# A change to a kernel

A Trainium2 kernel in raw Bass. Each change is traced through the code before it is run; then its result is given, and at the end why.

## The inputs

From the reference program:

~~~python
kernel_name = 'mk_xattn_ffn_d2_seqx_r4_72b4b3'
~~~

The reference program's inputs, by name, type and shape:

~~~text
x: float32 [8, 256, 256]
ctx_1024: float32 [8, 256, 256]
fside_Bx16xSxS2_0: float32 [8, 16, 256, 256]
mask_Bx1xSxS2_ik1: int32 [8, 1, 256, 256]
L0_xattn_W: float32 [256, 256]
L0_xattn_b: float32 [256]
L0_ffn_weight: float32 [256, 256]
L1_xattn_Wq: float32 [256, 256]
L1_xattn_Wk: float32 [256, 256]
L1_xattn_Wv: float32 [256, 256]
L1_xattn_Wo: float32 [256, 256]
L1_xattn_W1: float32 [1024, 256]
L1_xattn_b1: float32 [1024]
L1_xattn_W2: float32 [256, 1024]
L1_xattn_b2: float32 [256]
L1_xattn_g1: float32 [256]
L1_xattn_be1: float32 [256]
L1_xattn_g2: float32 [256]
L1_xattn_be2: float32 [256]
L1_ffn_Wr: float32 [256, 8]
L1_ffn_W1: float32 [8, 256, 1024]
L1_ffn_b1: float32 [8, 1024]
L1_ffn_W2: float32 [8, 1024, 256]
L1_ffn_b2: float32 [8, 256]
~~~

## The kernel

This version passes the check below. Parts that the changes do not touch are left out, as marked.

~~~python
from contextlib import ExitStack
from collections import namedtuple
import numpy as np
import concourse.bass as bass
from concourse import mybir
ALU = mybir.AluOpType
ACT = mybir.ActivationFunctionType
AX_X = mybir.AxisListType.X
F32 = mybir.dt.float32
F32R = mybir.dt.float32r
BF16 = mybir.dt.bfloat16
I32 = mybir.dt.int32
U32 = mybir.dt.uint32
P = 128
NB, SEQ, D = 8, 256, 256
H, DK = 16, 16
QT = SEQ // P
DC = D // P
FF = 1024
FC = FF // P
NTILE = NB * QT
E = 8
CAP = max(4, -(-NB * SEQ * 2 // E))
ST = CAP // P
EPS = 1e-5
MASKED = -1e30
ROUND = 12582912.0
NBITS = 30
DIGIT = 3
ROUNDS = NBITS // DIGIT
CANDS = 2 ** DIGIT
A, C = "A", "C"
BATCHES = range(NB)
class Quad(namedtuple("Quad", "kind b w")):
    @property
    def c(self):
        return self.w // 2
    @property
    def par(self):
        return self.w % 2
def timetable():
    grid = {}
    for b in BATCHES:
        for w in range(4):
            grid[8 * (b - 1) + (w if b < 2 else 2 * w)] = Quad(A, b, w)
            grid[8 * (b + 1) + (1 + w if b > NB - 3 else 1 + 2 * w)] = Quad(C, b, w)
    return grid
GRID = timetable()
FIRST, LAST = -16, 8 * (NB + 3)
ORDER = [GRID[pos] for pos in sorted(GRID)]
PLACE = {q: pos for pos, q in GRID.items()}
NUMBER = {q: n for n, q in enumerate(ORDER)}
C_ORDER = [q for q in ORDER if q.kind == C]
C_NUMBER = {q: n for n, q in enumerate(C_ORDER)}
MAX_TILE = {(q, half): (2 * [p for p in ORDER if p.par == q.par].index(q) + half) % 3 for q in ORDER for half in range(2)}
CHUNKS = [(q.kind, q.b, q.c) for q in ORDER if q.par == 1]
CHUNK_NO = {k: n for n, k in enumerate(CHUNKS)}
BEFORE_PROBS = [0 if n < 4 else CHUNK_NO[ORDER[n - 4].kind, ORDER[n - 4].b, ORDER[n - 4].c] + 1 for n in range(len(ORDER))]
def values_place(kind, b, c):
    return PLACE[Quad(kind, b, 2 * c + 1)] + 1
def values_step(kind, b, c):
    return 2 * values_place(kind, b, c) + 1
def normalised_by(step):
    return sum(values_step(*k) <= step for k in CHUNKS)
def jobs_before(step, first):
    return sum(16 * b + first < step for b in BATCHES)
def wait(eng, sem, value):
    if value > 0:
        eng.wait_ge(sem, value)
def build(nc, a, out):
    with ExitStack() as ctx:
        def sb(name, shape, dt=F32):
            return ctx.enter_context(nc.sbuf_tensor(name, shape, dt))
        def psum(name, shape=(P, 512), dt=F32):
            return ctx.enter_context(nc.psum_tensor(name, list(shape), dt))
        def sem(name):
            return ctx.enter_context(nc.semaphore(name))
        normed_dram = nc.dram_tensor("normed_dram", [NB * SEQ, D], F32).ap()
# ... lines 79 to 90 left out
        ident = sb("ident", [P, P])
        ident_b = sb("ident_b", [P, P], BF16)
        half_neg = sb("half_neg", [P, QT])
        st6 = {k: sb(f"st6_{k}", [P, QT, 6]) for k in "ABCFGR"}
# ... lines 95 to 106 left out
        def lay(name, shape, dt=F32):
            return layer_memory.enter_context(nc.sbuf_tensor(name, shape, dt))
# ... lines 109 to 140 left out
        with ExitStack() as start_memory:
            def start(name, shape):
                return start_memory.enter_context(nc.sbuf_tensor(name, shape, F32))
# ... lines 144 to 162 left out
        kept = sb("kept", [P, CANDS, E])
        count = sb("count", [P, E])
        flag = sb("flag", [P, NTILE, CANDS - 1, E], BF16)
        above = sb("above", [P, NTILE, E], BF16)
# ... lines 167 to 195 left out
        ps_m = [psum(f"ps_m{i}") for i in range(2)]
# ... lines 197 to 213 left out
        S = {n: sem(n) for n in (
            "const_b", "const_done", "wb_step", "wb_T", "wb_copied", "mask_ready", "x_biased",
            "qa_T", "q_ready_a", "wa_out", "x1_ready", "hb_T", "hb_T_copied", "had_out", "q_step", "q_capped",
            "q_int_ready", "q_int_T", "q_int_T_copied", "tern_out", "yq_ready", "x2_ready",
# ... lines 218 to 225 left out
        def chunk_number(kind, b, c):
            return CHUNK_NO[kind, b, c]
        def quad_of(pos):
            return GRID.get(pos)
        def number(quad):
            return NUMBER[quad]
        def half_number(quad, half):
            return 2 * NUMBER[quad] + half
        def group(quad, half):
            return (PLACE[quad] - 1 + half) % 2
        def previous_half(step):
            pos, half = divmod(step - 1, 2)
            return quad_of(pos + 1), half
        def upto(b):
            return min(max(b + 1, 0), NB)
        def pe_transposes(bank, src, idn, last_sem):
            for c in range(DC):
                for t in range(QT):
                    ins = nc.tensor.matmul(bank[:, (c * QT + t) * P:(c * QT + t + 1) * P],
                                           src[:, t, c * P:(c + 1) * P], idn[:, :],
                                           start=True, stop=True, is_transpose=True)
            ins.then_inc(last_sem, 1)
        def pe_token_major(bank, actT, weight, last_sem):
            for t in range(QT):
                for c in range(DC):
                    ins = nc.tensor.matmul(bank[:, t * D:(t + 1) * D], actT[:, c, t * P:(t + 1) * P],
                                           weight[:, c, :], start=(c == 0), stop=(c == DC - 1))
            ins.then_inc(last_sem, 1)
        def pe_feature_major(bank, actT, weight, last_sem):
            for o in range(DC):
                for c in range(DC):
                    ins = nc.tensor.matmul(bank[:, o * SEQ:(o + 1) * SEQ], weight[:, c, o * P:(o + 1) * P],
                                           actT[:, c, :], start=(c == 0), stop=(c == DC - 1))
            ins.then_inc(last_sem, 1)
        def queries(q):
            return q_op[q.kind][q.b % 2][:, q.c, q.par, :]
        def keys(q):
            return (k_op_a if q.kind == A else k_op_c[q.b % 2])[:, q.c, q.par, :]
        def pe_wait_maximum(pe, q, half):
            wait(pe, max_taken, half_number(q, half))
            if half == 0:
                if q.w == 0:
                    pe.wait_ge(S["q_ready_a"] if q.kind == A else S["q_ready_c"], q.b + 1)
                    if q.kind == C:
                        pe.wait_ge(S["k_ready"], q.b + 1)
                if q.kind == A:
                    pe.wait_ge(ld[f"k_a{q.w}"], 16 * (q.b + 1))
                    pe.wait_ge(S["mask_ready"], q.b + 1)
        def pe_maximum_scores(q, j, qt):
            r = slice(32 * j, 32 * j + 32)
            return nc.tensor.matmul(row_scores[:, j % 2, qt * SEQ:(qt + 1) * SEQ], queries(q)[r, qt * P:(qt + 1) * P],
                                    keys(q)[r, :], start=(q.kind == C and qt == 0), stop=(qt == QT - 1))
        def pe_wait_scores(pe, q, half):
            n = number(q)
            if half == 0:
                before = ORDER[n - 1] if n else None
            else:
                before = q
            if before is not None and before.kind == A:
                pe.wait_ge(exp_done, 2 * number(before) + 2 - half)
            elif before is not None:
                pe.wait_ge(bias_added, 2 * C_NUMBER[before] + 2 - half)
        def pe_scores(q, j, kb):
            r = slice(32 * j, 32 * j + 32)
            return nc.tensor.matmul(key_scores[:, j % 2, kb * SEQ:(kb + 1) * SEQ], keys(q)[r, kb * P:(kb + 1) * P],
                                    queries(q)[r, :], start=(q.kind == C and kb == 0), stop=(kb == QT - 1))
        def pe_mask(bank, q, way):
            nc.tensor.matmul(bank, ident_b[:, :], mask_bf[:, q.b % 2, way, :], start=True, stop=False)
        def pe_round(pe, now, then, half):
            if then is not None:
                pe_wait_maximum(pe, then, half)
                if then.kind == A:
                    for n in range(2):
                        pe_mask(row_scores[:, n, :], then, 0)
            if now is not None:
                pe_wait_scores(pe, now, half)
                if now.kind == A:
                    for n in range(2):
                        pe_mask(key_scores[:, n, :], now, 1)
                pe.wait_ge(max_added, half_number(now, half) + 1)
            for t in range(QT):
                if then is not None:
                    for j in heads_of(group(then, half)):
                        ins_then = pe_maximum_scores(then, j, t)
                if now is not None:
                    for j in heads_of(group(now, half)):
                        ins_now = pe_scores(now, j, t)
            if then is not None:
                ins_then.then_inc(max_scores, 1)
            if now is not None:
                ins_now.then_inc(scores_ready, 1)
        def pe_maximum_rows(pe, q, half):
            n = half_number(q, half)
            pe.wait_ge(max_taken, n + 1)
            wait(pe, max_added, n)
            for qt in range(QT):
                ins = nc.tensor.matmul(ps_r[:, qt * P:(qt + 1) * P], row_max[q.par][MAX_TILE[q, half]][:, qt, :], ident[:, :],
                                       start=True, stop=True, is_transpose=True)
            ins.then_inc(max_rows, 1)
        def pe_values(pe, q):
            last = number(q)
            first = NUMBER[Quad(q.kind, q.b, q.w - 1)]
            bank, v = ps_v, v_op[q.kind]
            step = values_step(q.kind, q.b, q.c)
            pe.wait_ge(exp_done, 2 * last + 2)
            wait(pe, norm_done, chunk_number(q.kind, q.b, q.c))
            if q.kind == A:
                pe.wait_ge(ld["v_a"], 16 * (q.b + 1))
            else:
                pe.wait_ge(S["v_ready"], q.b + 1)
            wait(pe, S["x1_ready"], jobs_before(step, 2))
            wait(pe, S["y_ready"], jobs_before(step, 36))
            wait(pe, S["gelu_done"], jobs_before(step, 42) + jobs_before(step, 45))
            for what in ("values", "sums"):
                col = 0 if what == "values" else SEQ
                for par in range(2):
                    for kb in range(QT):
                        for j in range(4):
                            f = q.c * P + 32 * j
                            left = v[:, par, kb, f:f + 32] if what == "values" else ones_op[:, par, :]
                            ins = nc.tensor.matmul(bank[32 * j:32 * j + 32, col:col + SEQ], left,
                                                   probs[:, (first, last)[par] % 4, j, kb, :],
                                                   start=(par == 0 and kb == 0), stop=(par == 1 and kb == 1))
            ins.then_inc(pv_done, 1)
        def pe_f1(pe, f, n):
            bank = ps_m[1] if n % 2 == 0 else ps_v
            for hc in (2 * n, 2 * n + 1):
                for c in range(DC):
                    ins = nc.tensor.matmul(bank[:, (hc % 2) * SEQ:(hc % 2 + 1) * SEQ],
                                           w_1[:, c, hc * P:(hc + 1) * P], zT[:, c, :],
                                           start=(c == 0), stop=(c == DC - 1))
            ins.then_inc(S["f1_out"], 1)
        def pe_f2(pe, f, quarter):
            t, half = divmod(quarter, 2)
            for hc in range(half * FC // 2, (half + 1) * FC // 2):
                ins = nc.tensor.matmul(ps_m[1][:, t * D:(t + 1) * D], hidT[:, hc, t * P:(t + 1) * P],
                                       w_2[:, hc, :], start=(hc == 0), stop=(hc == FC - 1))
            if quarter == 3:
                ins.then_inc(S["f2_out"], 1)
        def pe_side(pe, i, s):
            p, r, v, f, o = i + 2, i, i - 1, i - 2, i - 3
            step = 16 * i + s
            if s in (0, 3, 5) and o in BATCHES:
                pe_f2(pe, o, {0: 1, 3: 2, 5: 3}[s])
            if s == 2 and r in BATCHES:
                wait(pe, S["gelu_done"], 2 * jobs_before(step, 45))
                wait(pe, S["y_ready"], jobs_before(step, 36))
                pe.wait_ge(norm_done, normalised_by(step))
                if r == 0:
                    pe.wait_ge(ld["w"], 16 * N_WEIGHTS)
                pe_token_major(ps_v, attnT[A], w_a, S["wa_out"])
            if s == 2 and p in BATCHES:
                pe.wait_ge(ln_done["A"], p + 1)
                wait(pe, S["q_ready_a"], p)
                wait(pe, S["q_ready_c"], upto(i - 1))
                if p >= 2:
                    pe.wait_ge(S["wb_copied"], 2)
                pe_transposes(ps_m[0], nrm["A"], ident, S["qa_T"])
            if s == 3 and i == -1:
                pe_start(pe)
            if s == 3 and v in BATCHES:
                pe.wait_ge(S["q_ready_a"], upto(p))
                pe.wait_ge(S["q_ready_c"], v + 1)
                pe_token_major(ps_m[0], ctxT_c, w_v, S["v_out"])
            if s == 4 and r in BATCHES:
                pe.wait_ge(ln_done["B"], r + 1)
                pe.wait_ge(S["q_ready_a"], upto(p))
                wait(pe, S["v_ready"], upto(v))
                pe_transposes(ps_m[0], nrm["B"], ident, S["hb_T"])
            if s == 4 and f in BATCHES:
                wait(pe, S["x1_ready"], jobs_before(step, 2))
                pe.wait_ge(norm_done, normalised_by(step))
                wait(pe, S["gelu_done"], 2 * jobs_before(step, 45))
                pe_token_major(ps_v, attnT[C], w_o, S["wo_out"])
            if s == 5 and r in BATCHES:
                pe.wait_ge(S["hb_T_copied"], r + 1)
                pe_token_major(ps_m[0], hbT, had, S["had_out"])
            if s == 7 and f in BATCHES:
                pe.wait_ge(ln_done["F"], f + 1)
                wait(pe, S["yf_ready"], f)
                pe_transposes(ps_m[1], nrm["F"], ident, S["z_T"])
            if s == 7 and r in BATCHES:
                pe.wait_ge(S["q_int_ready"], r + 1)
                for c in range(DC):
                    for t in range(QT):
                        ins = nc.tensor.matmul(ps_m0_bf16(c * QT + t), q_int[:, t, c * P:(c + 1) * P],
                                               ident_b[:, :], start=True, stop=True, is_transpose=True)
                ins.then_inc(S["q_int_T"], 1)
            if s == 8 and r in BATCHES:
                pe.wait_ge(S["q_int_T_copied"], r + 1)
                pe_token_major(ps_m[0], q_intT, w_b_ternT, S["tern_out"])
            if s == 8 and f in BATCHES:
                pe.wait_ge(S["z_T_copied"], f + 1)
                pe_f1(pe, f, 0)
            if s == 10 and f in BATCHES:
                wait(pe, norm_done, normalised_by(step))
                pe.wait_ge(S["y_ready"], f + 1)
                wait(pe, S["x1_ready"], jobs_before(step, 2))
                pe_f1(pe, f, 1)
            if s == 10 and r in BATCHES:
                pe.wait_ge(ld["ctxT_c"], 16 * (r + 1))
                pe.wait_ge(S["yq_ready"], r + 1)
                pe_feature_major(ps_m[0], ctxT_c, w_k, S["k_out"])
            if s == 11 and o in BATCHES:
                pe.wait_ge(ln_done["R"], o + 1)
                wait(pe, S["k_ready"], upto(r))
                wait(pe, S["v_ready"], upto(v))
                wait(pe, S["logit_ready"], o)
                pe_transposes(ps_m[0], nrm["R"], ident, S["xr_T"])
            if s == 12 and o in BATCHES:
                pe.wait_ge(S["xr_T_copied"], o + 1)
                for t in range(QT):
                    for c in range(DC):
                        ins = nc.tensor.matmul(ps_m[0][:, t * E:(t + 1) * E], xrT[:, c, t * P:(t + 1) * P],
                                               w_r[:, c, :], start=(c == 0), stop=(c == DC - 1))
                ins.then_inc(S["logit_out"], 1)
            if s == 12 and f in BATCHES:
                pe.wait_ge(S["gelu_done"], 2 * f + 1)
                pe_f1(pe, f, 2)
            if s == 13 and r in BATCHES:
                pe.wait_ge(ln_done["C"], r + 1)
                pe.wait_ge(S["k_ready"], r + 1)
                wait(pe, S["logit_ready"], upto(o))
                pe_transposes(ps_m[0], nrm_c[r % 2], ident, S["xc_T"])
            if s == 13 and f in BATCHES:
                wait(pe, norm_done, normalised_by(step))
                pe_f1(pe, f, 3)
            if s == 14 and r in BATCHES:
                pe.wait_ge(S["xc_T_copied"], r + 1)
                pe_feature_major(ps_m[0], xcT, w_q, S["q_out"])
            if s == 14 and f in BATCHES:
                pe.wait_ge(S["gelu_done"], 2 * f + 2)
                pe_f2(pe, f, 0)
        def ps_m0_bf16(i):
            return ps_m[0][:, 0:256].bitcast(BF16)[:, i * P:(i + 1) * P]
        def pe_layers(pe):
            for step in range(2 * FIRST, 2 * LAST):
                pos, half = divmod(step, 2)
                now, then, past = quad_of(pos), quad_of(pos + 1), quad_of(pos - 1)
                maximised, of_half = previous_half(step)
                if now is not None or then is not None:
                    pe_round(pe, now, then, half)
                if maximised is not None:
                    pe_maximum_rows(pe, maximised, of_half)
                if half == 1 and past is not None and past.par == 1:
                    pe_values(pe, past)
                pe_side(pe, *divmod(step, 16))
        def ve_take_maximum(ve, q, half):
            n = number(q)
            ve.wait_ge(max_scores, 2 * n + half + 1)
            first = DK * (1 - q.par)
            g = group(q, half)
            of = row_max[q.par][MAX_TILE[q, half]][:, :, :].rearrange("p t (j r) -> p j t r", j=4)[:, 2 * g:2 * g + 2, :, first]
            if q.kind == A:
                nc.vector.tensor_reduce(of, row_scores[:, :, :].rearrange("p j (t k) -> p j t k", t=QT), AX_X, ALU.max
                                        ).then_inc(max_taken, 1)
                return
            m = C_NUMBER[q]
            ve.wait_ge(ld[f"bias_q{m % 2}"], 16 * (m // 2 + 1))
            for j in range(2):
                for qt in range(QT):
                    ins = nc.vector.tensor_tensor_reduce(
                        row_scores[:, j, qt * SEQ:(qt + 1) * SEQ], row_scores[:, j, qt * SEQ:(qt + 1) * SEQ], bias_q[:, m % 2, 2 * g + j, qt, :],
                        1.0, -3.0e38, ALU.add, ALU.max, of[:, j, qt:qt + 1])
            ins.then_inc(max_taken, 1)
        def ve_add_maximum(ve, q, half):
            g = group(q, half)
            r = slice(64 * g, 64 * g + 64)
            ve.wait_ge(max_rows, half_number(q, half) + 1)
            nc.vector.tensor_tensor(queries(q)[r, :], ps_r[r, 0:SEQ], queries(q)[r, :], ALU.add).then_inc(max_added, 1)
        def heads_of(g):
            return range(2 * g, 2 * g + 2)
        def heads(q, half):
            return slice(2 * group(q, half), 2 * group(q, half) + 2)
        def ve_add_bias(ve, q, half):
            n, m = number(q), C_NUMBER[q]
            ve.wait_ge(scores_ready, 2 * n + half + 1)
            if half == 0:
                ve.wait_ge(ld[f"bias_k{m % 2}"], 16 * (m // 2 + 1))
                wait(ve, pv_done, BEFORE_PROBS[n])
            nc.vector.tensor_tensor(probs[:, n % 4, heads(q, half), :, :].rearrange("p j t q -> p j (t q)"), key_scores[:, :, :],
                                    bias_k[:, m % 2, heads(q, half), :, :].rearrange("p j t q -> p j (t q)"),
                                    ALU.add).then_inc(bias_added, 1)
        def ve_normalise(ve, q):
            n = chunk_number(q.kind, q.b, q.c)
            ve.wait_ge(pv_done, n + 1)
            if q.c == 0:
                wait(ve, S["wa_out"] if q.kind == A else S["wo_out"], q.b)
            nc.vector.reciprocal(attnT[q.kind][:, q.c, :], ps_v[:, SEQ:2 * SEQ]).then_inc(inv_ready, 1)
            ve.wait_ge(inv_ready, n + 1)
            nc.vector.tensor_tensor(attnT[q.kind][:, q.c, :], ps_v[:, 0:SEQ], attnT[q.kind][:, q.c, :],
                                    ALU.mult).then_inc(norm_done, 1)
        def ve_ln_stats(ve, k, b, src):
            for t in range(QT):
                ins = nc.vector.bn_stats(st6[k][:, t, :], src(t))
            ins.then_inc(ln_bn[k], 1)
            ve.wait_ge(ln_bn[k], b + 1)
            for t in range(QT):
                ins = nc.vector.bn_aggr(mv[k][:, t, :], st6[k][:, t, :])
            ins.then_inc(ln_stats[k], 1)
        def ve_ln_apply(ve, k, b, dst, src):
            ve.wait_ge(ln_rstd[k], b + 1)
            for t in range(QT):
                ins = nc.vector.tensor_scalar(dst[:, t, :], src(t), mv[k][:, t, 0:1], rstd[k][:, t:t + 1],
                                              ALU.subtract, ALU.mult)
            ins.then_inc(ln_done[k], 1)
        def xtile(b):
            return lambda t: x_all[:, 2 * b + t, :]
        def xpair(b):
            return x_all[:, 2 * b:2 * b + 2, :]
        def ve_side(ve, i, s):
            p, r, f, o = i + 2, i, i - 2, i - 3
            if s == 0 and p in BATCHES:
                ve.wait_ge(ld["x0" if p == 0 else "x1" if p == 1 else "x"], 16)
                ve_ln_stats(ve, "A", p, xtile(p))
            if s == 1 and p in BATCHES:
                wait(ve, S["qa_T"], p)
                wait(ve, S["z_T"], p - 4)
                ve_ln_apply(ve, "A", p, nrm["A"], xtile(p))
            if s == 4 and i == -2:
                ve_start(ve)
            if s == 2 and r in BATCHES:
                ve.wait_ge(S["wa_out"], r + 1)
                ve.wait_ge(S["x_biased"], r + 1)
                nc.vector.tensor_tensor(xpair(r), ps_v[:, :].rearrange("p (t d) -> p t d", t=QT),
                                        xpair(r), ALU.add).then_inc(S["x1_ready"], 1)
                ve.wait_ge(S["x1_ready"], r + 1)
                ve_ln_stats(ve, "B", r, xtile(r))
            if s == 3 and r in BATCHES:
                wait(ve, S["hb_T"], r)
                wait(ve, S["x3_ready"], r - 3)
                ve_ln_apply(ve, "B", r, nrm["B"], xtile(r))
            if s == 4 and f in BATCHES:
                ve.wait_ge(S["wo_out"], f + 1)
                wait(ve, ln_done["G"], f - 1)
                nc.vector.tensor_tensor(y_attn[f % 2][:, :, :], ps_v[:, :].rearrange("p (t d) -> p t d", t=QT),
                                        nrm_c[f % 2][:, :, :], ALU.add).then_inc(S["y_ready"], 1)
                ve.wait_ge(S["y_ready"], f + 1)
                ve_ln_stats(ve, "F", f, lambda t: y_attn[f % 2][:, t, :])
            if s == 5 and f in BATCHES:
                wait(ve, S["z_T"], f)
                wait(ve, S["qa_T"], min(p + 1, NB))
                ve_ln_apply(ve, "F", f, nrm["F"], lambda t: y_attn[f % 2][:, t, :])
            if s == 6 and o in BATCHES:
                ve.wait_ge(S["f2_out"], o + 1)
                ve.wait_ge(S["yb_ready"], o + 1)
                nc.vector.tensor_tensor(y_attn[o % 2][:, :, :], ps_m[1][:, :].rearrange("p (t d) -> p t d", t=QT),
                                        y_attn[o % 2][:, :, :], ALU.add).then_inc(S["yf_ready"], 1)
                ve.wait_ge(S["yf_ready"], o + 1)
                ve_ln_stats(ve, "G", o, lambda t: y_attn[o % 2][:, t, :])
            if s == 5 and r in BATCHES:
                ve.wait_ge(S["had_out"], r + 1)
                nc.vector.tensor_reduce(q_amax[:, :], ps_m[0][:, :].rearrange("p (t d) -> p t d", t=QT), AX_X,
                                        ALU.max, apply_absolute_value=True).then_inc(S["q_step"], 1)
                ve.wait_ge(S["q_step"], r * 4 + 1)
                nc.vector.tensor_scalar(q_scale[:, :], q_amax[:, :], 1e-5, 1.0 / 7.0,
                                        ALU.max, ALU.mult).then_inc(S["q_step"], 1)
                ve.wait_ge(S["q_step"], r * 4 + 2)
                nc.vector.reciprocal(q_inv[:, :], q_scale[:, :]).then_inc(S["q_step"], 1)
                ve.wait_ge(S["q_step"], r * 4 + 3)
                wait(ve, S["x2_ready"], r)
                for t in range(QT):
                    ins = nc.vector.tensor_scalar(q_rnd[:, t, :], ps_m[0][:, t * D:(t + 1) * D], q_inv[:, t:t + 1],
                                                  ROUND, ALU.mult, ALU.add)
                ins.then_inc(S["q_step"], 1)
            if s == 6 and r in BATCHES:
                ve.wait_ge(S["q_step"], r * 4 + 4)
                nc.vector.tensor_scalar(q_rnd[:, :, :], q_rnd[:, :, :], -ROUND, 7.0,
                                        ALU.add, ALU.min).then_inc(S["q_capped"], 1)
                ve.wait_ge(S["q_capped"], r + 1)
                wait(ve, S["q_int_T"], r)
                nc.vector.tensor_scalar(q_int[:, :, :], q_rnd[:, :, :], -8.0, None,
                                        ALU.max).then_inc(S["q_int_ready"], 1)
            if s == 7 and o in BATCHES:
                wait(ve, S["x3_ready"], o)
                wait(ve, S["hb_T"], min(r + 1, NB))
                ve_ln_apply(ve, "G", o, nrm["G"], lambda t: y_attn[o % 2][:, t, :])
            if s == 9 and o in BATCHES:
                ve.wait_ge(S["x3_ready"], o + 1)
                ve_ln_stats(ve, "R", o, xtile(o))
            if s == 8 and r in BATCHES:
                ve.wait_ge(S["tern_out"], r + 1)
                for t in range(QT):
                    ins = nc.vector.scalar_tensor_tensor(q_rnd[:, t, :], ps_m[0][:, t * D:(t + 1) * D],
                                                         q_scale[:, t:t + 1], w_b_row[:, :], ALU.mult, ALU.mult)
                ins.then_inc(S["yq_ready"], 1)
            if s == 10 and o in BATCHES:
                wait(ve, S["xr_T"], o)
                wait(ve, S["stored_n"], 16 * o)
                ve_ln_apply(ve, "R", o, nrm["R"], xtile(o))
            if s == 10 and r in BATCHES:
                ve.wait_ge(S["x2_ready"], r + 1)
                ve_ln_stats(ve, "C", r, xtile(r))
            if s == 12 and o in BATCHES:
                ve.wait_ge(S["logit_out"], o + 1)
                nc.vector.tensor_copy(logits[:, 2 * o:2 * o + 2, :],
                                      ps_m[0][:, 0:QT * E].rearrange("p (t e) -> p t e", t=QT)
                                      ).then_inc(S["logit_ready"], 1)
            if s == 11 and r in BATCHES:
                wait(ve, S["y_ready"], r - 1)
                ve_ln_apply(ve, "C", r, nrm_c[r % 2], xtile(r))
        def ve_layers(ve):
            for step in range(2 * FIRST, 2 * LAST):
                pos, half = divmod(step, 2)
                now, then, past = quad_of(pos), quad_of(pos + 1), quad_of(pos - 1)
                maximised, of_half = previous_half(step)
                if then is not None:
                    ve_take_maximum(ve, then, half)
                if now is not None and now.kind == C:
                    ve_add_bias(ve, now, half)
                if maximised is not None:
                    ve_add_maximum(ve, maximised, of_half)
                ve_side(ve, *divmod(step, 16))
                if half == 1 and past is not None and past.par == 1:
                    ve_normalise(ve, past)
        def ac_exponentials(ac, q, half):
            n = number(q)
            of = probs[:, n % 4, heads(q, half), :, :].rearrange("p j t q -> p j (t q)")
            if q.kind == A:
                ac.wait_ge(scores_ready, 2 * n + half + 1)
                wait(ac, pv_done, BEFORE_PROBS[n])
                nc.scalar.activation(of, key_scores[:, :, :], ACT.Exp).then_inc(exp_done, 1)
            else:
                ac.wait_ge(bias_added, 2 * C_NUMBER[q] + half + 1)
                nc.scalar.activation(of, of, ACT.Exp).then_inc(exp_done, 1)
        def ac_queries(ac, kind, b, bank, ready):
            dst = q_op[kind][b % 2]
            for par in range(2):
                ins = nc.scalar.activation(dst[:, :, par, :], bank[:, :].rearrange("p (c q) -> p c q", c=DC), ACT.Copy,
                                           scale=sides[:, par:par + 1])
            ins.then_inc(ready, 1)
        def flat(tile):
            return tile[:, :, :].rearrange("p c q -> p (c q)")
        def ac_gelu(ac, f, n):
            for hc in range(4 * n, 4 * n + 4):
                bank = ps_m[1] if hc // 2 % 2 == 0 else ps_v
                ins = nc.scalar.activation(hidT[:, hc, :], bank[:, (hc % 2) * SEQ:(hc % 2 + 1) * SEQ],
                                           ACT.Gelu, bias=cols[:, 2 * DC + hc:2 * DC + hc + 1])
            ins.then_inc(S["gelu_done"], 1)
        def ac_side(ac, i, s):
            p, r, v, f, o = i + 2, i, i - 1, i - 2, i - 3
            if s == 3 and i == -1:
                ac_start(ac)
            if s == 2 and p in BATCHES:
                ac.wait_ge(S["qa_T"], p + 1)
                ac_queries(ac, A, p, ps_m[0], S["q_ready_a"])
            if s == 3 and v in BATCHES:
                ac.wait_ge(S["v_out"], v + 1)
# ... lines 674 to 716 left out
        def ac_layers(ac):
            for pos in range(FIRST, LAST):
                i, k = divmod(pos, 8)
                now = quad_of(pos)
                for half in range(2):
                    if now is not None:
                        ac_exponentials(ac, now, half)
                    ac_side(ac, i, 2 * k + half)
        def po_rstd(po, k, b):
            po.wait_ge(ln_stats[k], b + 1)
            nc.gpsimd.tensor_scalar(var_eps[k][:, :], mv[k][:, :, 1], EPS, None, ALU.add).then_inc(ln_eps[k], 1)
            po.wait_ge(ln_eps[k], b + 1)
            nc.gpsimd.tensor_tensor(rstd[k][:, :], var_eps[k][:, :], half_neg[:, :], ALU.pow).then_inc(ln_rstd[k], 1)
        def po_masks(po, p):
            po.wait_ge(ld["mask"], 16 * (p + 1))
            if p >= 2:
                po.wait_ge(scores_ready, 2 * NUMBER[Quad(A, p - 2, 3)] + 2)
            nc.gpsimd.tensor_scalar(mask_bf[:, p % 2, :, :], mask_int[:, :, :], 0, MASKED,
                                    ALU.is_equal, ALU.mult).then_inc(S["mask_ready"], 1)
# ... lines 736 to 775 left out
        def po_layers(po):
            for pos in range(FIRST, LAST):
                i, k = divmod(pos, 8)
                po_side(po, i, 2 * k)
                po_side(po, i, 2 * k + 1)
        def ve_constants(ve):
            nc.vector.tensor_copy(ident_b[:, :], ident[:, :]).then_inc(S["const_b"], 1)
        N_START = 11
        def ve_start(ve):
            done = [0]
            def step(ins):
                ins.then_inc(S["wb_step"], 1)
                done[0] += 1
                ve.wait_ge(S["wb_step"], done[0])
            ve.wait_ge(ld["w_b"], 16)
            step(nc.vector.tensor_reduce(w_b_abs[:, :], w_b[:, :, :], AX_X, ALU.add, apply_absolute_value=True))
            step(nc.vector.tensor_scalar(w_b_scale[:, :], w_b_abs[:, :], 1.0 / D, 1e-5, ALU.mult, ALU.max))
            step(nc.vector.tensor_scalar(w_b_half[:, :, 0], w_b_scale[:, :], 0.5, None, ALU.mult))
# ... lines 794 to 800 left out
        def pe_start(pe):
            pe.wait_ge(S["wb_step"], N_START)
            pe.wait_ge(S["q_ready_a"], 2)
            pe_transposes(ps_m[0], w_b_tern, ident, S["wb_T"])
            for c in range(DC):
                ins = nc.tensor.matmul(ps_m[1][:, c * P:(c + 1) * P], w_b_bc[:, c, :], ident[:, :],
                                       start=True, stop=True)
            ins.then_inc(S["wb_T"], 1)
        def ac_start(ac):
            ac.wait_ge(S["wb_T"], 2)
            nc.scalar.copy(flat(w_b_ternT), ps_m[0][:, :]).then_inc(S["wb_copied"], 1)
            nc.scalar.copy(w_b_row[:, :], ps_m[1][:, 0:D]).then_inc(S["wb_copied"], 1)
        def po_start(po):
            nc.gpsimd.memset(half_neg[:, :], -0.5).then_inc(S["const_done"], 1)
            for par in range(2):
                for n in range(3):
                    nc.gpsimd.memset(row_max[par][n][:, :, :], 0.0).then_inc(S["const_done"], 1)
            nc.gpsimd.memset(v_op[C][:, :, :, :], 0.0).then_inc(S["const_done"], 1)
            po.wait_ge(S["const_done"], 8)
# ... lines 820 to 822 left out
        def tok(ap):
            return ap[:, :, :].rearrange("p t e -> p (t e)")
        def every_tile(ap):
            return ap[:, :, :].to_broadcast([P, NTILE, E])
        def every_expert(ap):
            return ap[:, :, :].to_broadcast([P, NTILE, E])
        N_ROUTE = 5 + 6
        def ve_route(ve):
            done = [0]
            def step(ins):
                ins.then_inc(S["rt_step"], 1)
                done[0] += 1
                ve.wait_ge(S["rt_step"], done[0])
# ... lines 836 to 855 left out
        def ac_route(ac):
            ac.wait_ge(S["rt_step"], 2)
            nc.scalar.activation(rt_exp[:, :, :], rt_shift[:, :, :], ACT.Exp).then_inc(S["rt_exp"], 1)
# ... lines 859 to 884 left out
        def pe_threshold(pe):
            pe.wait_ge(S["rt_step"], N_ROUTE - 1)
            with pe.Fori(0, ROUNDS) as n:
                for t in range(NTILE):
                    if t % (NTILE // 2) == 0:
                        pe.wait_ge(S["flag_ready"], n * 2 + 1 + t // (NTILE // 2))
                    ins = nc.tensor.matmul(ps_m[0][:, 0:(CANDS - 1) * E], ones_b[:, :],
                                           flag[:, t, :, :].rearrange("p k e -> p (k e)"),
                                           start=(t == 0), stop=(t == NTILE - 1))
                ins.then_inc(S["rank_count"], 1)
        def pe_ranks(flags, last_sem):
            nc.tensor.matmul(ps_m[1][:, 0:P], upper_b[:, :], tok(flags), start=True, stop=False)
            for t in range(NTILE - 1):
                rest = NTILE - 1 - t
                ins = nc.tensor.matmul(ps_m[1][:, (t + 1) * E:P].rearrange("p (t e) -> p t e", e=E), ones_b[:, :],
                                       flags[:, t:t + 1, :].to_broadcast([P, rest, E]),
                                       start=False, stop=(rest == 1))
            ins.then_inc(last_sem, 1)
        def ve_slots(ve):
            n0 = 4 * ROUNDS
            done = [n0]
            def step(ins):
                ins.then_inc(S["rank_step"], 1)
                done[0] += 1
                ve.wait_ge(S["rank_step"], done[0])
            step(nc.vector.tensor_tensor(above[:, :, :], score[:, :, :], every_tile(cur), ALU.is_gt))
            step(nc.vector.tensor_tensor(equal[:, :, :], score[:, :, :], every_tile(cur), ALU.is_equal))
            ve.wait_ge(S["sel_out"], 2)
            step(nc.vector.tensor_reduce(count[:, :], ps_m[0][:, 0:P].rearrange("p (t e) -> p e t", t=NTILE),
                                         AX_X, ALU.add))
            step(nc.vector.tensor_scalar(room[:, 0, :], count[:, :], -1.0, float(CAP), ALU.mult, ALU.add))
            step(nc.vector.tensor_tensor(early[:, :, :], ps_m[1][:, 0:P].rearrange("p (t e) -> p t e", e=E),
                                         every_tile(room), ALU.is_lt))
# ... lines 918 to 936 left out
        def pe_slots(pe):
            n0 = 4 * ROUNDS
            pe.wait_ge(S["rank_step"], n0 + 2)
            nc.tensor.matmul(ps_m[0][:, 0:P], ones_b[:, :], tok(above), start=True, stop=True).then_inc(S["sel_out"], 1)
            pe_ranks(equal, S["sel_out"])
            pe.wait_ge(S["rank_step"], n0 + 7)
            pe_ranks(chosen, S["slot_out"])
        def ve_onehot(ve, e):
            wait(ve, S["comp_out"], e)
            nc.vector.tensor_tensor(block_info[:, :, :, :],
                                    in_block[:, :, bass.ds(e, 1), :].rearrange("p t o s -> p t (o s)")
                                    .rearrange("p t (s o) -> p t s o", o=1).to_broadcast([P, NTILE, ST, 5]),
                                    info[:, :, bass.ds(e, 1), :].to_broadcast([P, NTILE, ST, 5]), ALU.mult)
            nc.vector.tensor_tensor(onehot[:, :, :], place[:, :, bass.ds(e, 1)].to_broadcast([P, NTILE, P]),
                                    moe_f32[:, 2 * P:3 * P].rearrange("p (o s) -> p o s", o=1).to_broadcast([P, NTILE, P]),
                                    ALU.is_equal).then_inc(S["onehot_ready"], 1)
        def ve_slot_tokens(ve, e):
            ve.wait_ge(S["comp_out"], e + 1)
            nc.vector.tensor_copy(comp[:, :, :], ps_c[:, 0:ST * 5].rearrange("p (s c) -> p s c", c=5)
                                  ).then_inc(S["comp_copied"], 1)
            ve.wait_ge(S["comp_copied"], e + 1)
            wait(ve, S["scattered"], (e - 3) * 16 * ST)
            nc.vector.scalar_tensor_tensor(idx[e % 4][:, :], comp[:, :, 0], float(P), comp[:, :, 1],
                                           ALU.mult, ALU.add).then_inc(S["idx_ready"], 1)
            nc.vector.tensor_tensor(gate1[:, :], comp[:, :, 2], comp[:, :, 3], ALU.add).then_inc(S["gate_step"], 1)
            ve.wait_ge(S["gate_step"], e + 1)
            nc.vector.tensor_tensor(gate[e % 4][:, :], gate1[:, :], comp[:, :, 4], ALU.add).then_inc(S["gate_ready"], 1)
        def ve_split_tokens(ve, e):
            ve.wait_ge(S["xT_hi"], e + 1)
            for c in range(DC):
                ins = nc.vector.tensor_tensor(xT_l[:, c, :], ps_m[c][:, :], xT_h[:, c, :].bitcast(F32), ALU.subtract)
            ins.then_inc(S["xT_ready"], 1)
        def ve_first(ve):
            ve_onehot(ve, 0)
            ve_slot_tokens(ve, 0)
            ve_onehot(ve, 1)
            ve_slot_tokens(ve, 1)
            ve_onehot(ve, 2)
            ve_split_tokens(ve, 0)
# ... lines 976 to 996 left out
        def ve_low_w2(ve, e, n):
            ve.wait_ge(S["w2_hi"], 4 * e + n + 1)
            nc.vector.tensor_tensor(w2_l[:, 2 * n:2 * n + 2, :], w2e[:, 2 * n:2 * n + 2, :],
                                    w2_h[:, 2 * n:2 * n + 2, :].bitcast(F32), ALU.subtract).then_inc(S["w2_lo"], 1)
        def pe_compact(pe, e):
            pe.wait_ge(S["onehot_ready"], e + 1)
            wait(pe, S["comp_copied"], e)
            for t in range(NTILE):
                ins = nc.tensor.matmul(ps_c[:, 0:ST * 5], onehot[:, t, :],
                                       block_info[:, t, :, :].rearrange("p s c -> p (s c)"),
                                       start=(t == 0), stop=(t == NTILE - 1))
            ins.then_inc(S["comp_out"], 1)
        def pe_gathered(pe, e):
            pe.wait_ge(S["gathered"], (e + 1) * 16 * ST)
            wait(pe, S["xT_ready"], e)
            for c in range(DC):
                for st in range(ST):
                    ins = nc.tensor.matmul(ps_m[c][:, st * P:(st + 1) * P], xg[:, st, c * P:(c + 1) * P], ident[:, :],
                                           start=True, stop=True, is_transpose=True)
            ins.then_inc(S["xg_T"], 1)
        def pe_expert(pe, e):
            pe.wait_ge(S["xT_ready"], e + 1)
            pe.wait_ge(S["w1_lo"], e + 1)
            for hc in range(FC):
# ... lines 1021 to 1023 left out
                for c in range(DC):
                    for w, xT in ((w1_h, xT_h), (w1_h, xT_l), (w1_l, xT_h)):
                        ins = nc.tensor.matmul(ps_h[hc % 3][:, :], w[:, c, cols_h], xT[:, c, :],
                                               start=(n == 0), stop=(n == 3 * DC - 1))
                        n += 1
# ... lines 1029 to 1032 left out
            for i in range(2):
# ... lines 1034 to 1036 left out
                for st in (2 * i, 2 * i + 1):
                    n = 0
                    for hc in range(FC):
                        if st == 0:
                            pe.wait_ge(S["hid_ready"], e * FC + hc + 1)
                        for hid, w in ((hid_h, w2_h), (hid_h, w2_l), (hid_l, w2_h)):
                            ins = nc.tensor.matmul(ps_e[i][:, (st % 2) * D:(st % 2 + 1) * D],
                                                   hid[:, hc, st * P:(st + 1) * P], w[:, hc, :],
                                                   start=(n == 0), stop=(n == 3 * FC - 1))
                            n += 1
                ins.then_inc(S["w2_out"], 1)
        def ac_split_tokens(ac, e):
            ac.wait_ge(S["xg_T"], e + 1)
            for c in range(DC):
                ins = nc.scalar.copy(xT_h[:, c, :], ps_m[c][:, :])
            ins.then_inc(S["xT_hi"], 1)
        def ac_high_w1(ac, e, parts):
            for n in parts:
                half = slice((n % 2) * 512, (n % 2 + 1) * 512)
                nc.scalar.copy(w1_h[:, n // 2, half], w1e[:, n // 2, half]).then_inc(S["w1_hi"], 1)
        def ac_high_w2(ac, e, n):
            nc.scalar.copy(w2_h[:, 2 * n:2 * n + 2, :], w2e[:, 2 * n:2 * n + 2, :]).then_inc(S["w2_hi"], 1)
        def ac_first(ac):
            wait(ac, ld["w1e"], 16)
            ac_high_w1(ac, 0, range(4))
            ac_split_tokens(ac, 0)
# ... lines 1063 to 1088 left out
        def po_gather(po, e):
            po.wait_ge(S["idx_ready"], e + 1)
            wait(po, S["xg_T"], e)
            for st in range(ST):
                nc.gpsimd.indirect_dma_start(xg[:, st, :], None, normed_dram,
                                             bass.IndirectOffsetOnAxis(ap=idx[e % 4][:, st:st + 1], axis=0)
                                             ).then_inc(S["gathered"], 16)
        def po_low_w1(po, e):
            for n in range(4):
                half = slice((n % 2) * 512, (n % 2 + 1) * 512)
                po.wait_ge(S["w1_hi"], 4 * e + n + 1)
                ins = nc.gpsimd.tensor_tensor(w1_l[:, n // 2, half], w1e[:, n // 2, half],
                                              w1_h[:, n // 2, half].bitcast(F32), ALU.subtract)
            ins.then_inc(S["w1_lo"], 1)
        def po_scatter(po, e, i):
            for st in (2 * i, 2 * i + 1):
                po.wait_ge(S["y_gated"], 2 * e + i + 1)
                wait(po, S["scattered"], e * ST * 16)
                nc.gpsimd.indirect_dma_start(out, bass.IndirectOffsetOnAxis(ap=idx[e % 4][:, st:st + 1], axis=0),
                                             y_g[:, st, :], None, compute_op=ALU.add).then_inc(S["scattered"], 16)
        def po_first(po):
            po_low_w1(po, 0)
            po_gather(po, 0)
        def po_expert(po, e):
            if e + 1 < E:
                po_gather(po, e + 1)
            if e > 0:
                po_scatter(po, e - 1, 1)
            if e + 1 < E:
                po_low_w1(po, e + 1)
            po_scatter(po, e, 0)
            if e + 1 == E:
                po_scatter(po, e, 1)
        block = ctx.enter_context(nc.Block())
        @block.sync
        def _(sp):
            tokens = "(b t p) d -> b p t d"
            def load_keys(b, w):
                if b > 0:
                    sp.wait_ge(scores_ready, 2 * NUMBER[Quad(A, b - 1, w)] + 2)
                sp.dma_start(k_op_a[:, w // 2, w % 2, :], a["k_a"][b][:, w // 2, w % 2, :]).then_inc(ld[f"k_a{w}"], 16)
            def load_values(b):
                if b > 0:
                    sp.wait_ge(pv_done, CHUNK_NO[A, b - 1, 1] + 1)
                sp.dma_start(v_op[A][:, :, :, :], a["v_a"][b]).then_inc(ld["v_a"], 16)
            def load_mask(b):
                wait(sp, S["mask_ready"], b)
                sp.dma_start(mask_int[:, :, :], a["mask"][b]).then_inc(ld["mask"], 16)
            def load_context(b):
                wait(sp, S["v_out"], b)
                sp.dma_start(ctxT_c[:, :, :], a["ctxT"][b]).then_inc(ld["ctxT_c"], 16)
            def load_bias(q):
                m = C_NUMBER[q]
                if m == 0:
                    sp.wait_ge(S["wb_copied"], 2)
                if m >= 2:
                    sp.wait_ge(max_taken, 2 * NUMBER[C_ORDER[m - 2]] + 2)
                sp.dma_start(bias_q[:, m % 2, :, :, :], a["bias_q"][q.b, q.w]).then_inc(ld[f"bias_q{m % 2}"], 16)
                if m >= 2:
                    sp.wait_ge(bias_added, 2 * (m - 2) + 2)
                sp.dma_start(bias_k[:, m % 2, :, :, :], a["bias_k"][q.b, q.w]).then_inc(ld[f"bias_k{m % 2}"], 16)
            def store_x(o):
                sp.wait_ge(S["x3_ready"], o + 1)
                sp.dma_start(out.rearrange(tokens, p=P, t=QT)[o], xpair(o)).then_inc(S["stored_x"], 16)
            def store_normed(o):
                sp.wait_ge(ln_done["R"], o + 1)
                sp.dma_start(normed_dram.rearrange(tokens, p=P, t=QT)[o], nrm["R"][:, :, :]).then_inc(S["stored_n"], 16)
# ... lines 1156 to 1200 left out
            def next_weights(e):
                sp.wait_ge(S["w1_lo"], e + 1)
                sp.dma_start(w1e[:, :, :], a["w1e"][e + 1]).then_inc(ld["w1e"], 16)
                sp.wait_ge(S["w2_lo"], 4 * e + 4)
                sp.dma_start(w2e[:, :, :], a["w2e"][e + 1]).then_inc(ld["w2e"], 16)
# ... lines 1206 to 1209 left out
            sp.wait_ge(S["scattered"], 16 * ST * E)
        @block.tensor
        def _(pe):
            pe.wait_ge(ld["const"], 16 * N_CONST)
# ... lines 1214 to 1218 left out
            def first():
                pe_compact(pe, 0)
                pe_compact(pe, 1)
                pe_gathered(pe, 0)
# ... lines 1223 to 1226 left out
        def _(ve):
            ve.wait_ge(ld["const"], 16 * N_CONST)
            ve_constants(ve)
            ve.wait_ge(S["const_done"], 8)
            ve_layers(ve)
            ve_route(ve)
            ve_threshold(ve)
            ve_slots(ve)
            ve.wait_ge(ld["b2e"], 16 * E)
            ve_first(ve)
            for e in range(E):
                ve_expert(ve, e)
        @block.scalar
        def _(ac):
            ac.wait_ge(ld["const"], 16 * N_CONST)
            ac.wait_ge(S["const_done"], 8)
            ac_layers(ac)
            ac_route(ac)
            ac_first(ac)
            for e in range(E):
                ac_expert(ac, e)
        @block.gpsimd
        def _(po):
            po.wait_ge(ld["const"], 16 * N_CONST)
            po_start(po)
            po_layers(po)
            po.wait_ge(S["stored_x"], 16 * NB)
            po.wait_ge(S["stored_n"], 16 * NB)
            po_first(po)
            for e in range(E):
                po_expert(po, e)
N_CONST, N_WEIGHTS, N_MOE_CONST = 4, 9, 3
def kernel(**inputs):
# ... lines 1260 to 1278 left out
    def keys_first(m):
        return m.reshape(m.shape[:-2] + (SEQ, QT, P)).swapaxes(-3, -1)
    def rows_first(m):
        return m.reshape(m.shape[:-2] + (QT, P, SEQ)).swapaxes(-3, -2)
# ... lines 1283 to 1311 left out
    a = {k: nc.dram_tensor(f"in_{k}", v.shape, mybir.dt.from_np(v.dtype), kind="ExternalInput").ap() for k, v in arrays.items()}
    out = nc.dram_tensor("out", [NB * SEQ, D], F32, kind="ExternalOutput").ap()
# ... lines 1314 to 1323 left out
def hadamard(n):
    h = np.ones((1, 1))
    while h.shape[0] < n:
        h = np.block([[h, h], [h, -h]])
    return (h * n ** -0.5).astype(np.float32)
~~~

## The check

Each version is built for the chip and then run in the instruction-level simulator with its race detector on. The run must end, and the outputs must be finite and agree with the reference within bounds. A version can fail by a data race, a semaphore race, a deadlock, NaN or inf, wrong values, a read of memory that it has not written, or a refusal by the build. The simulator fills memory that was never written with NaN and refuses most reads of bytes that still belong to an earlier tile. The race detector takes semaphore waits and drains, with what follows from them, as order. Queue order serves between TensorE's matmuls and transposes, except in the row-tile case below; on another engine it does not order a compute instruction's write after an earlier compute instruction's read, whatever the distance. It also counts as data races, when nothing orders them, two engines on one PSUM bank and 32-partition quadrant, reads included; two matmuls from different row tiles of one tiling mode into one bank and quadrant; and two Pool instructions in which different Q7 cores both read or both write the same 16 partitions, the cores being counted from each operand's start partition. A wait on an engine's compute instruction covers its earlier compute instructions. Most reads of SBUF or PSUM bytes last written under another tensor's name are refused, padding included.

## Change 1, to the kernel above

~~~diff
--- before.py
+++ after.py
@@ -458,7 +458,11 @@
                 pe_f2(pe, f, 0)
         def ps_m0_bf16(i):
             return ps_m[0][:, 0:256].bitcast(BF16)[:, i * P:(i + 1) * P]
+        def pe_keep_busy(count):
+            for _ in range(count):
+                nc.tensor.matmul(ps_m[1][:, 0:P], ident_b[:, :], ident_b[:, :], start=True, stop=True)
         def pe_layers(pe):
+            pe_keep_busy(64)
             for step in range(2 * FIRST, 2 * LAST):
                 pos, half = divmod(step, 2)
                 now, then, past = quad_of(pos), quad_of(pos + 1), quad_of(pos - 1)
@@ -470,6 +474,8 @@
                 if half == 1 and past is not None and past.par == 1:
                     pe_values(pe, past)
                 pe_side(pe, *divmod(step, 16))
+                if -16 <= step <= 14 and step != -13:
+                    pe_keep_busy(10)
         def ve_take_maximum(ve, q, half):
             n = number(q)
             ve.wait_ge(max_scores, 2 * n + half + 1)
~~~

### Trace

1. Hunk one adds `pe_keep_busy(count)`: bf16 matmuls of `ident_b` by `ident_b` into `ps_m[1][:, 0:P]`, each `start=True, stop=True`, with no wait and no increment. It also calls `pe_keep_busy(64)` before the step loop. Hunk two calls `pe_keep_busy(10)` after `pe_side` for steps -16 to 14, except -13. The only memory touched is a read of `ident_b` and a write of 128 fp32 columns in bank `ps_m[1]`, all quadrants.

2. Operand legality. Both operands are [128,128] BF16 in SBUF, and the output is 512 bytes of one 2 KiB PSUM bank in fp32. `pe_mask` already uses `ident_b` as a stationary operand. No new allocation is made, so there is nothing to add up.

3. Is `ident_b` written before the 64 opening matmuls? The writer is `nc.vector.tensor_copy(ident_b[:, :], ident[:, :]).then_inc(S["const_b"], 1)`. The tensor block prints `pe.wait_ge(ld["const"], 16 * N_CONST)` and then lines 1214 to 1218 are left out. Whether the `const_b` wait stands there before `pe_layers` cannot be read, so nothing is rested on it.

4. Who else uses `ps_m[1]` in steps -16 to 14? `pe_f1`, `pe_f2`, the `z_T` transposes and `ac_gelu` belong to `f = i - 2` or `o = i - 3`, so they begin at i = 2, step 32 or later. The only printed user in the window is the start-up pair. `pe_start` writes `ps_m[1][:, c * P:(c + 1) * P]`, and `ac_start` reads `ps_m[1][:, 0:D]` into `w_b_row`.

5. First trips. Steps -16, -15 and -14 put dummy results in the bank before `pe_start`. At step -13 (i = -1, s = 3) `pe_start` overwrites columns 0 to 255 with start set. Both writers are TensorE with K = 128 and one full tile, and the Trainium skill's PSUM page says matmul writes land in issue order. That side holds, and skipping the dummies at -13 leaves the result alone for that step.

6. Step -12 runs ten dummies again. Has ACT finished reading by then? ACT waits `S["wb_T"]` at 2, then copies `ps_m[0]`, then copies `ps_m[1][:, 0:D]`, incrementing `wb_copied` to 2. PE's printed wait on `wb_copied` is under `s == 2` and `p >= 2`, first met at i = 0, step 2. That is too late for step -12, so other waits have to be examined.

7. At step -12, pos = -6 and half = 0, so `now` = A,0,2 (number 2) and `then` = A,0,3 (number 3). `pe_wait_scores` takes `before` = A,0,1 and waits `exp_done >= 2*1 + 2 - 0 = 4`. ACT reaches 4 with the second exponential of A,0,1, at pos = -7, half = 1. In `ac_layers` that exponential comes before `ac_side(ac, -1, 3)`, which calls `ac_start`. So value 4 covers neither copy.

8. The remaining waits of that step: `max_taken >= 6` and `max_added >= 5` come from VectorE. VectorE's printed work up to there waits on `max_scores`, `max_rows`, loads, `ln_rstd` and `qa_T`, none of which follows `ac_start`. `k_a3` at 16 and `mask_ready` at 1 are first loads and a Pool product; SP's wait for `wb_copied` is in `load_bias` for m = 0. `pe_maximum_rows` waits `max_taken >= 6` and `max_added >= 5` again. `pe_side` with i = -1, s = 4 has r = -1 and f = -3, so it waits for nothing.

9. Thus the ten writes to `ps_m[1][:, 0:128]` after step -12 are unordered with the ACT read of `ps_m[1][:, 0:256]`: same bytes, same bank, all quadrants. The Trainium skill's PSUM page calls a TensorE write beside a ScalarE read of one bank and quadrant a collision. If they land early, `w_b_row` would also take identity values.

10. Step -11, the next trip: half = 1, `before` = A,0,2, giving `exp_done >= 5`. That exponential follows `ac_start` on ACT, so a wait on it covers the copies. Dummies from -11 through 14 are ordered. Only step -12 is exposed.

11. Could the change hang? It adds neither wait nor increment, so every count stays as before.

12. Weighing: the unordered write at step -12 against `nc.scalar.copy(w_b_row[:, :], ps_m[1][:, 0:D])` is fixed by the printed semaphore values. Damaged `w_b_row` values would be a consequence of it and come later. The forecast is a data race on bank `ps_m[1]`.

Verdict before the run: it fails with a data race (chance of passing: 5 in 100).

### Result

The version failed with a data race.

~~~text
PsumBankConflict: PSUM bank conflict (core 0): PE WRITE(ps_m1) and the earlier Activation READ(ps_m1) both use PSUM bank 7, partitions 0-31, and nothing orders them: the earlier instruction is Activation instruction #10 and engine PE is only synchronized with Activation instructions through #8.
Prior Instruction I-9235 : ACT TensorCopy out=[dt.float32@w_b_row_set:[[256, 128], [1, 256]]] in=[dt.float32@ps_m1_set:[[512, 128], [1, 256]]]  update:S[wb_copied]++1
Current Instruction I-617 :  PE Matmult out=[dt.float32@ps_m1_set:[[512, 128], [1, 128]]] in=[dt.bfloat16@ident_b_set:[[128, 128], [1, 128]], dt.bfloat16@ident_b_set:[[128, 128], [1, 128]]] start_tensor_calc=True stop_tensor_calc=True tile_size=(128, 128) tile_position=(0, 0) 
~~~

## Trying a fix

Steps 7 to 9 found this. PE WRITE(ps_m1) is the step -12 filler; Activation #10 is the `w_b_row` copy, past the #8 that PE has synchronized with. A repair must order that filler after the second `wb_copied` increment; a wait there keeps its ten matmuls.

~~~diff
--- before.py
+++ after.py
@@ -475,4 +475,6 @@
                     pe_values(pe, past)
                 pe_side(pe, *divmod(step, 16))
+                if step == -12:
+                    pe.wait_ge(S["wb_copied"], 2)
                 if -16 <= step <= 14 and step != -13:
                     pe_keep_busy(10)
~~~

The new wait orders the step -12 matmuls, and all later PE work, after both ACT copies. It should not deadlock: ACT needs only the scores and `wb_T` that PE issued by step -13. Printed users of `ps_m[1]` next appear at step 39. What remains is the left-out code, chiefly the wait for `ident_b` before the opening matmuls, though no message named that tensor's read as the fault. A pass is likely. Chance of passing: 93 in 100.

The patched version passed the check.

The run confirms that a wait at step -12 removes the race, for the checker; the patched version was not run on a chip. The patch cures the fault and keeps every filler batch. It gives up overlap: step -12's filler and the next round's first two `pe_mask` matmuls now follow the copies. "ACT needs only the scores and `wb_T`" is too narrow: ACT also waits `const_done` and `qa_T`, and its left-out lines were guessed at. "A repair must order that filler after the second `wb_copied` increment" is too strict: leaving out the filler at step -12 would also remove this pair, and so would a wait for `exp_done` at 5, whose exponential follows both copies on ACT.

## Why change 1 failed

The deciding rule is the check's own, and the Trainium skill's PSUM page gives it too: two engines on one bank and quadrant need an order.

In the kernel before the change, no printed line writes `ps_m[1]` between `pe_start` and the wait on `wb_copied` at step 2.

A run on a chip could go wrong: the page has such a pair raise `PSUM_COLLISION` with wrong read data (not run).

The trace in hindsight. The forecast was right, and steps 6 to 9 decided it.

Step 3 left the `const_b` order open; the patched version keeps the same 64 opening reads of `ident_b`, which settles it for the checker. Step 8 leaned on printed VectorE and Pool lines with `ve_start` partly and `po_side` wholly left out; the message confirms that nothing there adds the order. Its list of VectorE's printed waits also omits `const_done`, `ln_bn` and `wb_step`; no printed increment of these follows `ac_start`, so its conclusion stands. Step 10's claim that -11 onward is ordered agrees with the pass, but the wait added at step -12 already orders those steps, so the pass does not test `exp_done >= 5` alone.

To carry over. When filler matmuls write a borrowed PSUM bank, take each insertion point and compare the highest count already waited for, directly or through another engine, with the position of the bank's last reader in its own engine's order; skipping the filler only in the step that fills the bank does not protect the read that follows.
